# A change to a kernel

A Trainium2 kernel in raw Bass. Each change is traced through the code before it is run; then its result is given, and at the end why.

## The inputs

From the reference program:

~~~python
kernel_name = 'mk_seq_preln_d1_jaxref_r8_8492e7'
~~~

The reference program's inputs, by name, type and shape:

~~~text
L0_attn_x: float32 [2, 1024, 128]
L0_attn_h_filter: float32 [4, 128]
L0_attn_g_filter: float32 [4, 128]
L0_attn_h_synth: float32 [4, 128]
L0_attn_g_synth: float32 [4, 128]
L0_attn_norm_gamma: float32 [128]
L0_attn_norm_beta: float32 [128]
L0_ffn_gate_w: float32 [16, 128]
L0_ffn_up_w: float32 [16, 512, 128]
L0_ffn_up_b: float32 [16, 512]
L0_ffn_gw: float32 [16, 512, 128]
L0_ffn_gb: float32 [16, 512]
L0_ffn_down_w: float32 [16, 128, 512]
L0_ffn_down_b: float32 [16, 128]
L0_ffn_sh_gate_w: float32 [256, 128]
L0_ffn_sh_up_w: float32 [256, 128]
L0_ffn_sh_down_w: float32 [128, 256]
~~~

## The kernel

This version passes the check below. Parts that the changes do not touch are left out, as marked.

~~~python
from contextlib import ExitStack
import concourse.bass as bass
from concourse import mybir
ALU = mybir.AluOpType
ACT = mybir.ActivationFunctionType
AX = mybir.AxisListType
F32 = mybir.dt.float32
F16 = mybir.dt.float16
BF16 = mybir.dt.bfloat16
I32 = mybir.dt.int32
U32 = mybir.dt.uint32
P = 128
LN_EPS = 1e-5
ATTN_EPS = 1e-6
HEAD = 8
def wavelet_attention_moe(nc, x, packed, weights, shared, down_b, out):
    NB, SEQ, C = x.shape
    TOK = NB * SEQ
    E, _, KINDS, FT, _ = weights.shape
    SHT = shared.shape[1] // KINDS
    CAP = -(-TOK * 2 // E)
    BLK = TOK // 256
    BPB = BLK // NB
    NT = TOK // P
    N1, N2 = SEQ // 2, SEQ // 4
    ROW = C + E
    GBUF = 6
    CH = CAP // P
    BITS = 30
    HI = 16
    h_rows = nc.dram_tensor("h_rows", [TOK, ROW], F32)
    ctx = ExitStack()
    with ctx:
        ctx.enter_context(nc.allow_low_precision(reason="exact integers"))
        def sb(name, shape, dt=F32):
            return ctx.enter_context(nc.sbuf_tensor(name, shape, dt))
        def sem(name):
            return ctx.enter_context(nc.semaphore(name))
        bank = [ctx.enter_context(nc.psum_tensor(f"bank{i}", [P, 512], F32)) for i in range(8)]
        ident = sb("ident", [P, P])
# ... lines 41 to 46 left out
        half_pow = sb("half_pow", [P, NT])
# ... lines 48 to 51 left out
        gamma_bc = consts[:, 160:160 + C]
# ... lines 53 to 57 left out
        diag = sb("diag", [P, 14, P])
        sh_wT = sb("sh_wT", [P, 6, P])
        x_tok = sb("x_tok", [P, NT, C])
        x1 = sb("x1", [P, NT, C])
        hrow = sb("hrow", [P, NT, ROW])
        hT = sb("hT", [P, NT, P])
        wT = sb("wT", [P, E, KINDS, FT, P])
        area = sb("area", [P, 2048 + 4 * 514 + 2 * 516 + 2 * 514 * 2 + 4 * 258])
        at = [0]
        def carve(n, base=None):
            if base is not None:
                at[0] = base
            a = area[:, at[0]:at[0] + n]
            at[0] += n
            return a
        xn_tok = carve(2048, 0).rearrange("p (i c) -> p i c", i=NT)
        xp = carve(4 * 514).rearrange("p (r b n) -> p r b n", r=2, b=NB)
# ... lines 75 to 77 left out
        h2p = carve(2 * 258).rearrange("p (b n) -> p b n", b=NB)
        ap_ = carve(2 * 258).rearrange("p (b n) -> p b n", b=NB)
# ... lines 80 to 98 left out
        SGB = 1024 // CAP
        sgate_e = sgate[:, :, :].rearrange("p t n -> p (t n)").rearrange("p (s n) -> p s n", n=CAP)
        UP_BANKS = [bank[i] for i in (0, 1, 2, 6, 7)]
        def up_bank(q):
            return UP_BANKS[q % len(UP_BANKS)]
        stats = sb("stats", [P, NT, 6])
        small = sb("small", [P, 8, NT])
# ... lines 106 to 116 left out
        s_ident = sem("s_ident")
        s_pool = sem("s_pool")
        s_masks = sem("s_masks")
        s_diag = sem("s_diag")
        s_comb = sem("s_comb")
        s_xb = sem("s_xb")
        s_var = sem("s_var")
        s_rstd = sem("s_rstd")
        s_const = sem("s_const")
        s_shift = sem("s_shift")
        s_pad = sem("s_pad")
        s_xnv = sem("s_xnv")
        s_xna = sem("s_xna")
        s_h1 = sem("s_h1")
        s_h1a = sem("s_h1a")
# ... lines 132 to 136 left out
        s_attnT = sem("s_attnT")
        s_apv = sem("s_apv")
        s_apa = sem("s_apa")
        s_up2h = sem("s_up2h")
        s_up2 = sem("s_up2")
        s_r1v = sem("s_r1v")
        s_r1a = sem("s_r1a")
        s_tn = sem("s_tn")
        s_x1b = sem("s_x1b")
        s_hnv = sem("s_hnv")
        s_hna = sem("s_hna")
        s_xnT = sem("s_xnT")
        s_xp = sem("s_xp")
        s_l1 = sem("s_l1")
        s_l2 = sem("s_l2")
# ... lines 152 to 157 left out
        s_up1 = sem("s_up1")
        s_t = sem("s_t")
        s_hTp = sem("s_hTp")
        s_hT = sem("s_hT")
        s_logit = sem("s_logit")
# ... lines 163 to 200 left out
        h_v = h_rows[:, :].rearrange("(k p r) c -> p k (r c)", p=P, r=2)
        PHASE = ((1, 0), (0, 1), (1, 1), (0, 2))
        TAPS = (((0, 0), (1, 1), (2, 2)), ((3, 1), (4, 2)))
        def tap_sum(f, k):
            return (taps[:, 8 + 4 * f:9 + 4 * f], comb[:, f, 2:3], taps[:, 11 + 4 * f:12 + 4 * f],
                    comb[:, f, 0:1], comb[:, f, 1:2])[k]
        def tiles(b):
            return slice(b * NT // NB, (b + 1) * NT // NB)
        def fill(it, plan):
            for at_step, do in plan.items():
                n, off = divmod(it - at_step, 6)
                if off == 0 and 0 <= n < NT // 4:
                    do(n)
        block = ctx.enter_context(nc.Block())
        @block.sync
        def _(sp):
            def load_x(b):
                sp.dma_start(x_tok[:, tiles(b), :].rearrange("p (k r) c -> p k (r c)", r=2),
                             x_v[:, b * BPB:(b + 1) * BPB, :]).then_inc(s_x[b], 16)
            load_x(0)
            sp.dma_start(consts[:, :], packed).then_inc(s_const, 16)
            load_x(1)
            sp.dma_start(sh_wT[:, :, :], shared).then_inc(s_shw, 16)
            for e in range(E):
                sp.dma_start(wT[:, e, :, :, :], weights[e]).then_inc(s_wT[e], 16)
            for b in range(NB):
                sp.wait_ge(s_hnv, 2 * (b + 1))
                sp.wait_ge(s_hna, 2 * (b + 1))
                sp.wait_ge(s_hrow, 1)
                sp.dma_start(h_v[:, b * BPB:(b + 1) * BPB, :],
                             hrow[:, tiles(b), :].rearrange("p (k r) c -> p k (r c)", r=2)).then_inc(s_hstore, 16)
            sp.dma_start(down_b_bc[:, :, :].rearrange("p e c -> p (e c)"),
                         down_b.rearrange("e c -> (e c)").partition_broadcast(P)).then_inc(s_db_in, 16)
            for n in range(NT // 4):
                sp.wait_ge(s_base, n + 1)
                sp.dma_start(out_v[:, 2 * n:2 * n + 2, :],
                             x1[:, 4 * n:4 * n + 4, :].rearrange("p (k r) c -> p k (r c)", r=2)).then_inc(s_store, 16)
            sp.wait_ge(s_hstore, 16 * NB)
            sp.wait_ge(s_store, 16 * (NT // 4))
            sp.wait_ge(s_scat, 16 * CH * E)
        @block.gpsimd
        def _(pool):
            step = [0]
            def link(ins):
                step[0] += 1
                ins.then_inc(s_pool, 1)
                pool.wait_ge(s_pool, step[0])
# ... lines 248 to 268 left out
            link(pool.affine_select(out=sel_lo[:, :], in_=sel_lo[:, :], compare_op=ALU.is_ge, fill=0.0, base=0,
                                    pattern=[[1, P]], channel_multiplier=-8))
            link(pool.affine_select(out=sel_lo[:, :], in_=sel_lo[:, :], compare_op=ALU.is_ge, fill=0.0, base=7,
                                    pattern=[[-1, P]], channel_multiplier=8))
            pool.iota(token_no[:, :], pattern=[[1, 2], [256, BLK], [0, E]], base=0, channel_multiplier=2,
                      allow_small_or_imprecise_dtypes=True).then_inc(s_masks, 1)
            def rsqrt(n, w):
                pool.wait_ge(s_var, n + 1)
                v = small[:, 5, w]
                link(pool.tensor_scalar(v, v, LN_EPS, None, ALU.add))
                pool.tensor_tensor(small[:, 6, w], v, half_pow[:, w], ALU.pow).then_inc(s_rstd, 1)
            rsqrt(0, tiles(0))
            rsqrt(1, tiles(1))
            pool.wait_ge(s_const, 16)
            pool.wait_ge(s_xp, 4)
            acc, part = h1p[:, 1, 1:N1 + 1], sgate[:, 0, :]
            for k, (r, o) in enumerate(PHASE):
                dst = part if k else acc
                link(pool.tensor_tensor(dst, xp[:, r, 1, o:o + N1], taps[:, 4 + k:5 + k].to_broadcast([P, N1]), ALU.mult))
                if k:
                    ins = pool.tensor_tensor(acc, acc, part, ALU.add)
                    if k < 3:
                        link(ins)
            ins.then_inc(s_h1p, 1)
            pool.wait_ge(s_xnv, NB)
            pool.wait_ge(s_xna, NB)
            pool.tensor_tensor(x_tok[:, :, :], x_tok[:, :, :],
                               beta_bc.unsqueeze(1).to_broadcast([P, NT, C]), ALU.add).then_inc(s_xb, 1)
            for n in range(2, 6):
                rsqrt(n, tiles(n // 2 - 1))
            def gather(e):
                g, k = divmod(e, 8)
                if e >= GBUF:
                    pool.wait_ge(s_eo, CH * (e - GBUF + 1))
                for c in range(CH):
                    pool.indirect_dma_start(out=gath[:, e % GBUF, c, :], out_offset=None, in_=h_rows[:, :],
                                            in_offset=bass.IndirectOffsetOnAxis(ap=rows[:, g, c, k:k + 1], axis=0),
                                            ).then_inc(s_gath[e % GBUF], 16)
            def scatter(e):
                g, k = divmod(e, 8)
                pool.wait_ge(s_eo, CH * (e + 1))
                if e == 0:
                    pool.wait_ge(s_store, 16 * (NT // 4))
                else:
                    pool.wait_ge(s_scat, 16 * CH * e)
                for c in range(CH):
                    pool.indirect_dma_start(out=out_rows, in_=eo[:, e % 2, c, :], in_offset=None,
                                            out_offset=bass.IndirectOffsetOnAxis(ap=rows[:, g, c, k:k + 1], axis=0),
                                            compute_op=ALU.add).then_inc(s_scat, 16)
# ... lines 318 to 325 left out
        def weigh(act, e):
            act.wait_ge(s_eb, e + 1)
            for c in range(CH):
                act.activation(eo[:, e % 2, c, :], eo[:, e % 2, c, :], ACT.Copy,
                               scale=gath[:, e % GBUF, c, C + e:C + e + 1]).then_inc(s_eo, 1)
        @block.scalar
        def _(act):
            def diagonals(first, scales):
                for k, scale in enumerate(scales):
                    last = act.activation(diag[:, first + k, :], ident[:, :], ACT.Copy, scale=scale)
                last.then_inc(s_diag, 1)
            def norm_tiles(n, those, dst, src, sem_done):
                act.wait_ge(s_shift, n)
                for i in those:
                    last = act.activation(dst(i), src(i), ACT.Identity, bias=small[:, 4, i:i + 1],
                                          scale=small[:, 6, i:i + 1])
                    if i % 4 == 3:
                        last.then_inc(sem_done, 1)
            def odd(b):
                return range(b * NT // NB + 1, (b + 1) * NT // NB, 2)
            act.wait_ge(s_ident, 1)
            act.wait_ge(s_const, 16)
            diagonals(0, [taps[:, 4 + k:5 + k] for k in range(4)])
            for b in range(NB):
                norm_tiles(b + 1, odd(b), lambda i: xn_tok[:, i, :], lambda i: x_tok[:, i, :], s_xna)
            act.wait_ge(s_pad, 1)
            for b in range(NB):
                for r in range(2):
                    act.wait_ge(s_xnT, 2 * b + r + 1)
                    act.copy(xp[:, r, b, 1:N1 + 1], bank[2 * b + r][:, :]).then_inc(s_xp, 1)
            act.wait_ge(s_comb, 1)
            diagonals(9, [tap_sum(1, k) for k in range(5)])
            diagonals(4, [tap_sum(0, k) for k in range(5)])
            act.wait_ge(s_h1, 1)
            act.copy(h1p[:, 0, 1:N1 + 1], bank[4][:, :]).then_inc(s_h1a, 1)
            act.wait_ge(s_l2, 1)
            act.activation(expf[:, :], l2f[:, :], ACT.Exp).then_inc(s_exp, 1)
            act.wait_ge(s_qvT, 1)
            act.copy(vT[:, :], bank[6][:, :]).then_inc(s_vT, 1)
            act.wait_ge(s_qvT, 2)
            act.copy(kT[:, :], bank[7][:, :]).then_inc(s_kT, 1)
            act.wait_ge(s_attnT, 2)
            act.copy(ap_[:, 1, 1:N2 + 1], bank[7][:, 0:N2]).then_inc(s_apa, 1)
            for b in range(NB):
                act.wait_ge(s_up2, b + 1)
                act.copy(r1p[:, b, 2:N1 + 2:2], bank[5 + b][:, 0:N2]).then_inc(s_r1a, 1)
            def keep_hT(n):
                act.wait_ge(s_hTp, n + 1)
                act.copy(hT[:, 4 * n:4 * n + 4, :].rearrange("p i t -> p (i t)"), bank[6 + n % 2][:, :]).then_inc(s_hT, 1)
            def psum_t(i):
                return bank[i // 4][:, (i % 4) * P:(i % 4 + 1) * P]
            norm_tiles(3, range(4, 8), lambda i: x1[:, i, :], psum_t, s_tn)
            norm_tiles(4, odd(0), lambda i: hrow[:, i, 0:C], lambda i: x1[:, i, :], s_hna)
            norm_tiles(5, range(12, 16), lambda i: x1[:, i, :], psum_t, s_tn)
            keep_hT(0)
            keep_hT(1)
            norm_tiles(6, odd(1), lambda i: hrow[:, i, 0:C], lambda i: x1[:, i, :], s_hna)
            keep_hT(2)
            keep_hT(3)
            act.wait_ge(s_logit, 1)
            act.activation(sel[:, 0, :], bank[4][:, 0:256], ACT.Sigmoid).then_inc(s_score, 1)
            act.wait_ge(s_score, 1)
            act.copy(hrow[:, :, C:ROW].rearrange("p (k r) e -> p k r e", r=2),
                     sel[:, 0, :].rearrange("p (r e k) -> p k r e", r=2, e=E)).then_inc(s_hrow, 1)
            for n in range(4):
# ... lines 391 to 406 left out
        def _(dve):
            step = [0]
            def link(ins):
                step[0] += 1
                ins.then_inc(s_dve, 1)
                dve.wait_ge(s_dve, step[0])
            def row_stats(src, those):
                for i in those:
                    last = dve.bn_stats(stats[:, i, :], src(i))
                return last
            def norm_small(last, b):
                w = tiles(b)
                link(last)
                m_e, v_e, m_o, v_o = (stats[:, w, k] for k in (1, 2, 4, 5))
                dve.tensor_tensor(small[:, 1, w], m_e, m_o, ALU.subtract)
                dve.tensor_tensor(small[:, 2, w], v_e, v_o, ALU.add)
                link(dve.tensor_tensor(small[:, 0, w], m_e, m_o, ALU.add))
                link(dve.scalar_tensor_tensor(small[:, 3, w], small[:, 1, w], 0.25, small[:, 1, w], ALU.mult, ALU.mult))
                dve.scalar_tensor_tensor(small[:, 5, w], small[:, 2, w], 1.0 / C, small[:, 3, w],
                                         ALU.mult, ALU.add).then_inc(s_var, 1)
            def norm_stats(src, b):
                w = tiles(b)
                norm_small(row_stats(src, range(w.start, w.stop)), b)
            def norm_tiles(n, b, those, dst, src, sem_done=None):
                w = tiles(b)
                dve.wait_ge(s_rstd, n)
                dve.scalar_tensor_tensor(small[:, 4, w], small[:, 0, w], -0.5, small[:, 6, w], ALU.mult,
                                         ALU.mult).then_inc(s_shift, 1)
                dve.wait_ge(s_shift, n)
                for i in those:
                    last = dve.tensor_scalar(dst(i), src(i), small[:, 6, i:i + 1], small[:, 4, i:i + 1], ALU.mult, ALU.add)
                    if sem_done is not None and i % 4 == 2:
                        last.then_inc(sem_done, 1)
                return last
            def even(b):
                return range(b * NT // NB, (b + 1) * NT // NB, 2)
            dve.wait_ge(s_ident, 1)
            dve.tensor_reduce(pick[:, :], ident[:, :].rearrange("p (a e) -> p e a", e=8), AX.X, ALU.add)
            tok = lambda i: x_tok[:, i, :]
            dve.wait_ge(s_x[0], 16)
            norm_stats(tok, 0)
            dve.wait_ge(s_const, 16)
            syn = taps[:, 8:16].rearrange("p (f k) -> p f k", f=2)
            dve.tensor_tensor(comb[:, :, 0:1], syn[:, :, 0:1], syn[:, :, 1:2], ALU.add)
            dve.tensor_tensor(comb[:, :, 1:2], syn[:, :, 2:3], syn[:, :, 3:4], ALU.add)
            dve.tensor_tensor(comb[:, :, 2:3], syn[:, :, 1:2], syn[:, :, 2:3], ALU.add).then_inc(s_comb, 1)
            norm_tiles(1, 0, even(0), lambda i: xn_tok[:, i, :], tok, s_xnv)
            dve.wait_ge(s_x[1], 16)
            norm_stats(tok, 1)
            norm_tiles(2, 1, even(1), lambda i: xn_tok[:, i, :], tok, s_xnv)
            for b in range(NB):
                dve.wait_ge(s_xp, 2 * b + 2)
                dst = l1p[:, b, 1:N1 + 1]
                for k, (r, o) in enumerate(PHASE):
                    src = xp[:, r, b, o:o + N1]
                    if k == 0:
                        ins = dve.tensor_scalar(dst, src, taps[:, 0:1], None, ALU.mult)
                    else:
                        ins = dve.scalar_tensor_tensor(dst, src, taps[:, k:k + 1], dst, ALU.mult, ALU.add)
                    if k < 3:
                        link(ins)
                ins.then_inc(s_l1, 1)
            dve.wait_ge(s_l1, NB)
            def level2(dst, t0):
                link(dve.tensor_scalar(dst, l1p[:, :, 0:N1:2], taps[:, t0:t0 + 1], None, ALU.mult))
                for k in range(1, 4):
                    ins = dve.scalar_tensor_tensor(dst, l1p[:, :, k:k + N1:2], taps[:, t0 + k:t0 + k + 1], dst,
                                                   ALU.mult, ALU.add)
                    if k < 3:
                        link(ins)
                return ins
# ... lines 478 to 485 left out
            for b in range(NB):
                dve.tensor_scalar(kvz[:, b, C:], same8[:, 0:P:HEAD], zsum[:, b:b + 1], None, ALU.mult)
            level2(h2p[:, :, 1:N2 + 1], 4).then_inc(s_h2, 1)
            dve.wait_ge(s_kv, 1)
            dve.tensor_tensor(kvz[:, :, 0:C], bank[6][:, 0:256].rearrange("p (b n) -> p b n", b=NB),
                              same8[:, :].unsqueeze(1).to_broadcast([P, NB, P]), ALU.mult).then_inc(s_kvm, 1)
            dve.wait_ge(s_nd, 1)
            nd = [bank[6 + b][:, 0:2 * (C + 16)].rearrange("p (t c) -> p t c", t=2) for b in range(NB)]
# ... lines 494 to 496 left out
            for b in range(NB):
                dve.tensor_tensor(attn_tok[:, b, :, :].rearrange("p t (h d) -> p t h d", d=HEAD),
                                  nd[b][:, :, 0:C].rearrange("p t (h d) -> p t h d", d=HEAD),
                                  rden[:, b, :, :].unsqueeze(3).to_broadcast([P, N2 // P, C // HEAD, HEAD]),
                                  ALU.mult).then_inc(s_attn, 1)
            dve.wait_ge(s_attnT, 1)
            dve.tensor_copy(ap_[:, 0, 1:N2 + 1], bank[6][:, 0:N2]).then_inc(s_apv, 1)
            dve.wait_ge(s_up2h, 1)
            for b in range(NB):
                dve.wait_ge((s_apv, s_apa)[b], 1)
                dst = r1p[:, b, 1:N1 + 1:2]
                for k, o in TAPS[0]:
                    ins = dve.scalar_tensor_tensor(dst, ap_[:, b, o:o + N2], tap_sum(0, k),
                                                   dst if k else bank[4][:, b * N2:(b + 1) * N2], ALU.mult, ALU.add)
                    if k < 2:
                        link(ins)
                ins.then_inc(s_r1v, 1)
            def psum_t(i):
                return bank[i // 4][:, (i % 4) * P:(i % 4 + 1) * P]
            def stats_t(b):
                for n in (2 * b, 2 * b + 1):
                    dve.wait_ge(s_up1, n + 1)
                    last = row_stats(psum_t, range(4 * n, 4 * n + 4))
                norm_small(last, b)
            def block_out(b):
                last = norm_tiles(3 + 2 * b, b, range(8 * b, 8 * b + 4), lambda i: x1[:, i, :], psum_t)
                link(last)
                dve.wait_ge(s_tn, b + 1)
                if b == 0:
                    dve.wait_ge(s_xb, 1)
                w = tiles(b)
                link(dve.tensor_tensor(x1[:, w, :], x1[:, w, :], gamma_bc.unsqueeze(1).to_broadcast([P, NT // NB, C]), ALU.mult))
                dve.tensor_tensor(x1[:, w, :], x1[:, w, :], x_tok[:, w, :], ALU.add).then_inc(s_x1b, 1)
                dve.wait_ge(s_x1b, b + 1)
                norm_stats(lambda i: x1[:, i, :], b)
            def features(b):
                norm_tiles(4 + 2 * b, b, even(b), lambda i: hrow[:, i, 0:C], lambda i: x1[:, i, :], s_hnv)
            stats_t(0)
            block_out(0)
            stats_t(1)
            features(0)
            block_out(1)
            features(1)
            dve.wait_ge(s_scT, 1)
            link(dve.tensor_copy(score2[:, :].rearrange("p (t r) -> p r t", r=2),
                                 bank[5][:, 0:256].rearrange("p (r t) -> p r t", r=2)))
            thr, cand, inc = ibits[:, 0:1], ibits[:, 1:2], ibits[:, 2:3]
            dve.memset(thr, 0)
            link(dve.memset(cand, 1 << (BITS - 1)))
            def shared_hid(n, t):
                dve.wait_ge(s_shsil, SHT * n + t + 1)
                dve.wait_ge(s_shu, SHT * n + t + 1)
                if n:
                    dve.wait_ge(s_shout, n)
                dve.tensor_tensor(sh_hid[:, t, :], bank[2 + t][:, :], sgate[:, t, :], ALU.mult).then_inc(s_shhid, 1)
            def shared_add(n):
                dve.wait_ge(s_shout, n + 1)
                dve.tensor_tensor(x1[:, 4 * n:4 * n + 4, :].rearrange("p i c -> p (i c)"), bank[4][:, :],
                                  x1[:, 4 * n:4 * n + 4, :].rearrange("p i c -> p (i c)"), ALU.add).then_inc(s_base, 1)
            for it in range(BITS):
                bit = BITS - 1 - it
# ... lines 558 to 574 left out
            link(dve.scalar_tensor_tensor(eq, scan, rneed[:, :], eq, ALU.is_le, ALU.mult))
            dve.scalar_tensor_tensor(chosen, eq, 1.0, gt, ALU.mult, ALU.add, accum_out=cnt[:, 3:4]).then_inc(s_cnt, 1)
            dve.wait_ge(s_cnt, BITS + 2)
            link(dve.tensor_tensor_scan(scan, chosen, chosen, 0.0, ALU.add, ALU.max))
            dve.wait_ge(s_tot, BITS + 2)
            dve.scalar_tensor_tensor(pos, scan, bank[5][:, 511:512], chosen, ALU.add, ALU.mult).then_inc(s_pos, 1)
            dve.wait_ge(s_posT, 1)
            link(dve.tensor_scalar(slot_i[:, 0, :].rearrange("p (r k e) -> p r k e", r=2, k=BLK),
# ... lines 583 to 592 left out
            dve.tensor_tensor(one_lo[:, :, :, :], one_lo[:, :, :, :],
                              token_no[:, :].rearrange("p (n e) -> p n e", e=8).unsqueeze(2).to_broadcast([P, 32, HI, 8]),
                              ALU.mult).then_inc(s_hot, 1)
            dve.wait_ge(s_tab, 1)
            link(dve.tensor_tensor(ext[:, :].rearrange("p (b e) -> p b e", e=8),
# ... lines 598 to 608 left out
            def keep_x(e):
                dve.wait_ge(s_xsT, e + 1)
                if e >= 2:
                    dve.wait_ge(s_gu, FT * (e - 1))
                dve.tensor_copy(xselT[:, e % 2, :], bank[5][:, 0:CAP]).then_inc(s_xs, 1)
            def add_bias(e):
                dve.wait_ge(s_dn, e + 1)
                if e >= 2:
                    dve.wait_ge(s_scat, 16 * CH * (e - 1))
                dve.tensor_tensor(eo[:, e % 2, :, :], bank[3 + e % 2][:, 0:CAP].rearrange("p (c d) -> p c d", c=CH),
                                  down_b_bc[:, e, :].unsqueeze(1).to_broadcast([P, CH, C]), ALU.add).then_inc(s_eb, 1)
            dve.wait_ge(s_db_in, 16)
            keep_x(0)
            for q in range(E * FT):
# ... lines 623 to 626 left out
                dve.scalar_tensor_tensor(hidden[:, e % 2, j, :], up_bank(q)[:, 0:CAP], biasT[:, 0, j, e:e + 1],
                                         sgate_e[:, q % SGB, :], ALU.add, ALU.mult).then_inc(s_hid, 1)
                if j == 1 and e > 0:
                    add_bias(e - 1)
                if j == 2 and e + 1 < E:
                    keep_x(e + 1)
            add_bias(E - 1)
        @block.tensor
        def _(pe):
            pe.wait_ge(s_ident, 1)
            for b in range(NB):
                for r in range(2):
                    pe.wait_ge((s_xnv, s_xna)[r], 2 * b + 2)
                    for k in range(BPB):
                        last = pe.transpose(bank[2 * b + r][:, k * P:(k + 1) * P], xn_tok[:, 2 * (b * BPB + k) + r, :],
                                            ident[:, :])
                    last.then_inc(s_xnT, 1)
            pe.wait_ge(s_diag, 1)
            pe.wait_ge(s_xp, 2)
            for k, (r, o) in enumerate(PHASE):
                last = pe.matmul(bank[4][:, :], diag[:, k, :], xp[:, r, 0, o:o + N1], start=(k == 0), stop=(k == 3))
            last.then_inc(s_h1, 1)
            def place(n, t):
                blk, par = divmod(4 * n + t, 2)
                return blk // BPB, par, (blk % BPB) * P, bank[n][:, t * P:(t + 1) * P]
            def add_xn(n):
                pe.wait_ge(s_xp, 2 * (n // 2) + 2)
                for t in range(4):
                    b, par, m0, dst = place(n, t)
                    pe.matmul(dst, xp[:, par, b, m0 + 1:m0 + 1 + P], ident[:, :], start=(t == 0), stop=False,
                              skip_group_check=True)
            def synth(n, those, band, d0):
                for t in those:
                    b, par, m0, dst = place(n, t)
                    for k, o in TAPS[par]:
                        last = pe.matmul(dst, band[:, b, m0 + o:m0 + o + P], diag[:, d0 + k, :], start=False,
                                         stop=(d0 == 4 and o == 2), skip_group_check=True)
                return last
            def synth2_high(n, those=range(4)):
                if n // 2 == 0:
                    pe.wait_ge(s_h1a, 1)
                else:
                    pe.wait_ge(s_h1p, 1)
                pe.wait_ge(s_diag, 2)
                synth(n, those, h1p, 9)
            def synth2_low(n):
                pe.wait_ge(s_diag, 3)
                pe.wait_ge(s_r1v, n // 2 + 1)
                pe.wait_ge(s_r1a, n // 2 + 1)
                synth(n, range(4), r1p, 4).then_inc(s_up1, 1)
            add_xn(0)
            add_xn(1)
# ... lines 679 to 705 left out
            pe.wait_ge(s_h2, 1)
            for k, o in TAPS[0]:
                last = pe.matmul(bank[4][:, :], diag[:, 9 + k, :], h2p[:, :, o:o + N2], start=(k == 0), stop=(o == 2))
            last.then_inc(s_up2h, 1)
            for b in range(NB):
                pe.wait_ge(s_attn, b + 1)
                for t in range(2):
                    last = pe.transpose(bank[6 + b][:, t * P:(t + 1) * P], attn_tok[:, b, t, :], ident[:, :])
                last.then_inc(s_attnT, 1)
            pe.wait_ge(s_diag, 3)
            for b in range(NB):
                if b:
                    pe.wait_ge(s_apv, 1)
                for k, o in TAPS[1]:
                    pe.matmul(bank[5 + b][:, 0:N2], diag[:, 9 + k, :], h2p[:, b, o:o + N2], start=(k == 3), stop=False,
                              skip_group_check=True)
                pe.wait_ge((s_apv, s_apa)[b], 1)
                for k, o in TAPS[1]:
                    last = pe.matmul(bank[5 + b][:, 0:N2], diag[:, 4 + k, :], ap_[:, b, o:o + N2], start=False,
                                     stop=(o == 2), skip_group_check=True)
                last.then_inc(s_up2, 1)
            synth2_low(0)
            synth2_high(1, (2, 3))
            synth2_low(1)
            for n in (2, 3):
                synth2_high(n)
                synth2_low(n)
            def features_T(n):
                pe.wait_ge(s_hnv, n + 1)
                pe.wait_ge(s_hna, n + 1)
                if n >= 2:
                    pe.wait_ge(s_hT, n - 1)
                for t in range(4):
                    last = pe.transpose(bank[6 + n % 2][:, t * P:(t + 1) * P], hrow[:, 4 * n + t, 0:C], ident[:, :])
                last.then_inc(s_hTp, 1)
            def router(n):
                pe.wait_ge(s_hT, n + 1)
                for i in range(4 * n, 4 * n + 4):
                    blk, par = divmod(i, 2)
                    o = par * P + blk
                    last = pe.matmul(bank[4][:, o:par * P + P:BLK], hT[:, i, :], gate_wT, start=True, stop=True)
                return last
            features_T(0)
            features_T(1)
            router(0)
            router(1)
            features_T(2)
            features_T(3)
            router(2)
            router(3).then_inc(s_logit, 1)
            pe.wait_ge(s_score, 1)
            for r in range(2):
                last = pe.transpose(bank[5][:, r * P:(r + 1) * P], sel[:, 0, r * P:(r + 1) * P], ident[:, :])
            last.then_inc(s_scT, 1)
            pe.wait_ge(s_masks, 1)
            def count(n, *pairs):
                pe.wait_ge(s_cnt, n)
                for k, (mask, col) in enumerate(pairs):
                    last = pe.matmul(bank[5][:, 511:512], mask[:, :], cnt[:, col:col + 1], start=(k == 0),
                                     stop=(k == len(pairs) - 1))
                last.then_inc(s_tot, 1)
            def shared_up(n, t, kind):
                if n:
                    pe.wait_ge(s_shhid, SHT * (n - 1) + t + 1)
                rhs = hT[:, 4 * n:4 * n + 4, :].rearrange("p i t -> p (i t)")
                pe.matmul(bank[2 * kind + t][:, :], sh_wT[:, 2 * kind + t, :], rhs, start=True,
                          stop=True).then_inc((s_shg, s_shu)[kind], 1)
            def shared_down(n, half):
                if half == 0:
                    pe.wait_ge(s_shhid, SHT * (n + 1))
                    if n:
                        pe.wait_ge(s_base, n)
                for t in (2 * half, 2 * half + 1):
                    for k in range(SHT):
                        last = pe.matmul(bank[4][:, t * P:(t + 1) * P], sh_hid[:, k, t * P:(t + 1) * P], sh_wT[:, 4 + k, :],
                                         start=(k == 0), stop=(k == SHT - 1))
                if half:
                    last.then_inc(s_shout, 1)
# ... lines 784 to 807 left out
            pe.wait_ge(s_itTe, 1)
            pe.matmul(bank[5][:, 256:512], sel_lo[:, :], itabT[:, :], start=True, stop=True).then_inc(s_spread, 1)
            def turn_x(e):
                pe.wait_ge(s_gath[e % GBUF], 16 * CH * (e // GBUF + 1))
                if e == 0:
                    pe.wait_ge(s_rows, 1)
                else:
                    pe.wait_ge(s_xs, e)
                for c in range(CH):
                    last = pe.transpose(bank[5][:, c * P:(c + 1) * P], gath[:, e % GBUF, c, 0:C], ident[:, :])
                last.then_inc(s_xsT, 1)
            LAG = 3
            def down(q):
                e, j = divmod(q, FT)
                pe.wait_ge(s_hid, q + 1)
                if j == 0 and e >= 2:
                    pe.wait_ge(s_eb, e - 1)
                for c in range(CH):
                    last = pe.matmul(bank[3 + e % 2][:, c * P:(c + 1) * P], hidden[:, e % 2, j, c * P:(c + 1) * P],
                                     wT[:, e, 2, j, :], start=(j == 0 and c == 0), stop=(j == FT - 1),
                                     skip_group_check=True)
                if j == FT - 1:
                    last.then_inc(s_dn, 1)
            pe.wait_ge(s_base, 4)
            turn_x(0)
            for q in range(E * FT):
                e, j = divmod(q, FT)
                if j == 0:
                    pe.wait_ge(s_wT[e], 16)
                    pe.wait_ge(s_xs, e + 1)
                if q >= len(UP_BANKS):
                    pe.wait_ge(s_hid, q - len(UP_BANKS) + 1)
                pe.matmul(up_bank(q)[:, 0:CAP], wT[:, e, 0, j, :], xselT[:, e % 2, :], start=True, stop=True)
                pe.matmul(up_bank(q)[:, CAP:2 * CAP], wT[:, e, 1, j, :], xselT[:, e % 2, :], start=True,
                          stop=True).then_inc(s_gu, 1)
                if q >= LAG:
                    down(q - LAG)
# ... lines 845 to 848 left out
_OUTS = [((2, 1024, 128), 'float32')]
def _laid_out(inputs):
# ... lines 851 to 854 left out
    E, F, D = ffn("up_w").shape
# ... lines 856 to 868 left out
def kernel(**inputs):
# ... lines 870 to 875 left out
    for name, a in _laid_out(inputs).items():
        arrays[f"in_{name}_dram"] = a
        args.append(nc.dram_tensor(f"in_{name}_dram", a.shape, _mybir.dt.from_np(a.dtype), kind="ExternalInput").ap())
    for i, (shape, dtype) in enumerate(_OUTS):
        dt = _mybir.dt.from_np(_np.dtype(dtype))
        args.append(nc.dram_tensor(f"out_{i}_dram", shape, dt, kind="ExternalOutput").ap())
# ... lines 882 to 885 left out
~~~

## The check

Each version is built for the chip and then run in the instruction-level simulator with its race detector on. The run must end, and the outputs must be finite and agree with the reference within bounds. A version can fail by a data race, a semaphore race, a deadlock, NaN or inf, wrong values, a read of memory that it has not written, or a refusal by the build. The simulator fills memory that was never written with NaN and refuses most reads of bytes that still belong to an earlier tile. The race detector takes semaphore waits and drains, with what follows from them, as order. Queue order serves between TensorE's matmuls and transposes, except in the row-tile case below; on another engine it does not order a compute instruction's write after an earlier compute instruction's read, whatever the distance. It also counts as data races, when nothing orders them, two engines on one PSUM bank and 32-partition quadrant, reads included; two matmuls from different row tiles of one tiling mode into one bank and quadrant; and two Pool instructions in which different Q7 cores both read or both write the same 16 partitions, the cores being counted from each operand's start partition. A wait on an engine's compute instruction covers its earlier compute instructions. Most reads of SBUF or PSUM bytes last written under another tensor's name are refused, padding included.

## Change 1, to the kernel above

~~~diff
--- before.py
+++ after.py
@@ -120,7 +120,6 @@
         s_diag = sem("s_diag")
         s_comb = sem("s_comb")
         s_xb = sem("s_xb")
-        s_var = sem("s_var")
         s_rstd = sem("s_rstd")
         s_const = sem("s_const")
         s_shift = sem("s_shift")
@@ -141,7 +140,9 @@
         s_up2 = sem("s_up2")
         s_r1v = sem("s_r1v")
         s_r1a = sem("s_r1a")
-        s_tn = sem("s_tn")
+        s_stats = sem("s_stats")
+        s_centred = sem("s_centred")
+        s_mean = sem("s_mean")
         s_x1b = sem("s_x1b")
         s_hnv = sem("s_hnv")
         s_hna = sem("s_hna")
@@ -204,6 +205,13 @@
         def tap_sum(f, k):
             return (taps[:, 8 + 4 * f:9 + 4 * f], comb[:, f, 2:3], taps[:, 11 + 4 * f:12 + 4 * f],
                     comb[:, f, 0:1], comb[:, f, 1:2])[k]
+        NORMS = [("x", 0), ("x", 1), ("t", 0), ("t", 1), ("x1", 0), ("t", 2), ("x1", 1), ("t", 3), ("x1", 2), ("x1", 3)]
+        def norm_no(kind, g):
+            return NORMS.index((kind, g)) + 1
+        def shift_no(kind, g):
+            return sum(k != "t" for k, _ in NORMS[:norm_no(kind, g)])
+        def group(g):
+            return slice(4 * g, 4 * g + 4)
         def tiles(b):
             return slice(b * NT // NB, (b + 1) * NT // NB)
         def fill(it, plan):
@@ -272,13 +280,26 @@
                                     pattern=[[-1, P]], channel_multiplier=8))
             pool.iota(token_no[:, :], pattern=[[1, 2], [256, BLK], [0, E]], base=0, channel_multiplier=2,
                       allow_small_or_imprecise_dtypes=True).then_inc(s_masks, 1)
-            def rsqrt(n, w):
-                pool.wait_ge(s_var, n + 1)
-                v = small[:, 5, w]
-                link(pool.tensor_scalar(v, v, LN_EPS, None, ALU.add))
-                pool.tensor_tensor(small[:, 6, w], v, half_pow[:, w], ALU.pow).then_inc(s_rstd, 1)
-            rsqrt(0, tiles(0))
-            rsqrt(1, tiles(1))
+            def norm_scale(n):
+                kind, g = NORMS[n - 1]
+                w = tiles(g) if kind == "x" else group(g)
+                mean_e, m2_e, mean_o, m2_o = (stats[:, w, k] for k in (1, 2, 4, 5))
+                neg_mean, half, var, rstd, shift = (small[:, k, w] for k in range(5))
+                pool.wait_ge(s_stats, n)
+                pool.tensor_tensor(half, mean_e, mean_o, ALU.subtract)
+                pool.tensor_tensor(var, m2_e, m2_o, ALU.add)
+                link(pool.tensor_tensor(neg_mean, mean_e, mean_o, ALU.add))
+                pool.tensor_scalar(neg_mean, neg_mean, -0.5, None, ALU.mult).then_inc(s_mean, 1)
+                pool.tensor_scalar(half, half, 0.5, None, ALU.mult)
+                link(pool.tensor_scalar(var, var, 1.0 / C, LN_EPS, ALU.mult, ALU.add))
+                link(pool.tensor_tensor(half, half, half, ALU.mult))
+                link(pool.tensor_tensor(var, var, half, ALU.add))
+                pool.tensor_tensor(rstd, var, half_pow[:, w], ALU.pow).then_inc(s_rstd, 1)
+                if kind != "t":
+                    pool.wait_ge(s_rstd, n)
+                    pool.tensor_tensor(shift, neg_mean, rstd, ALU.mult).then_inc(s_shift, 1)
+            norm_scale(1)
+            norm_scale(2)
             pool.wait_ge(s_const, 16)
             pool.wait_ge(s_xp, 4)
             acc, part = h1p[:, 1, 1:N1 + 1], sgate[:, 0, :]
@@ -294,8 +315,8 @@
             pool.wait_ge(s_xna, NB)
             pool.tensor_tensor(x_tok[:, :, :], x_tok[:, :, :],
                                beta_bc.unsqueeze(1).to_broadcast([P, NT, C]), ALU.add).then_inc(s_xb, 1)
-            for n in range(2, 6):
-                rsqrt(n, tiles(n // 2 - 1))
+            for n in range(3, len(NORMS) + 1):
+                norm_scale(n)
             def gather(e):
                 g, k = divmod(e, 8)
                 if e >= GBUF:
@@ -334,25 +355,28 @@
                 for k, scale in enumerate(scales):
                     last = act.activation(diag[:, first + k, :], ident[:, :], ACT.Copy, scale=scale)
                 last.then_inc(s_diag, 1)
-            def norm_tiles(n, those, dst, src, sem_done):
-                act.wait_ge(s_shift, n)
+            def norm_tiles(those, dst, src):
                 for i in those:
                     last = act.activation(dst(i), src(i), ACT.Identity, bias=small[:, 4, i:i + 1],
-                                          scale=small[:, 6, i:i + 1])
-                    if i % 4 == 3:
-                        last.then_inc(sem_done, 1)
-            def odd(b):
-                return range(b * NT // NB + 1, (b + 1) * NT // NB, 2)
+                                          scale=small[:, 3, i:i + 1])
+                return last
+            def norm_x(b):
+                act.wait_ge(s_shift, b + 1)
+                norm_tiles(range(8 * b + 1, 8 * b + 8, 2), lambda i: xn_tok[:, i, :],
+                           lambda i: x_tok[:, i, :]).then_inc(s_xna, 1)
+            def keep_xp(b, r):
+                act.wait_ge(s_xnT, 2 * b + r + 1)
+                act.copy(xp[:, r, b, 1:N1 + 1], bank[2 * b + r][:, :]).then_inc(s_xp, 1)
             act.wait_ge(s_ident, 1)
             act.wait_ge(s_const, 16)
             diagonals(0, [taps[:, 4 + k:5 + k] for k in range(4)])
-            for b in range(NB):
-                norm_tiles(b + 1, odd(b), lambda i: xn_tok[:, i, :], lambda i: x_tok[:, i, :], s_xna)
+            norm_x(0)
             act.wait_ge(s_pad, 1)
-            for b in range(NB):
-                for r in range(2):
-                    act.wait_ge(s_xnT, 2 * b + r + 1)
-                    act.copy(xp[:, r, b, 1:N1 + 1], bank[2 * b + r][:, :]).then_inc(s_xp, 1)
+            keep_xp(0, 0)
+            keep_xp(0, 1)
+            norm_x(1)
+            keep_xp(1, 0)
+            keep_xp(1, 1)
             act.wait_ge(s_comb, 1)
             diagonals(9, [tap_sum(1, k) for k in range(5)])
             diagonals(4, [tap_sum(0, k) for k in range(5)])
@@ -369,19 +393,11 @@
             for b in range(NB):
                 act.wait_ge(s_up2, b + 1)
                 act.copy(r1p[:, b, 2:N1 + 2:2], bank[5 + b][:, 0:N2]).then_inc(s_r1a, 1)
-            def keep_hT(n):
-                act.wait_ge(s_hTp, n + 1)
-                act.copy(hT[:, 4 * n:4 * n + 4, :].rearrange("p i t -> p (i t)"), bank[6 + n % 2][:, :]).then_inc(s_hT, 1)
-            def psum_t(i):
-                return bank[i // 4][:, (i % 4) * P:(i % 4 + 1) * P]
-            norm_tiles(3, range(4, 8), lambda i: x1[:, i, :], psum_t, s_tn)
-            norm_tiles(4, odd(0), lambda i: hrow[:, i, 0:C], lambda i: x1[:, i, :], s_hna)
-            norm_tiles(5, range(12, 16), lambda i: x1[:, i, :], psum_t, s_tn)
-            keep_hT(0)
-            keep_hT(1)
-            norm_tiles(6, odd(1), lambda i: hrow[:, i, 0:C], lambda i: x1[:, i, :], s_hna)
-            keep_hT(2)
-            keep_hT(3)
+            for g in range(NT // 4):
+                act.wait_ge(s_shift, shift_no("x1", g))
+                norm_tiles((4 * g + 2, 4 * g + 3), lambda i: hrow[:, i, 0:C], lambda i: x1[:, i, :]).then_inc(s_hna, 1)
+                act.wait_ge(s_hTp, g + 1)
+                act.copy(hT[:, group(g), :].rearrange("p i t -> p (i t)"), bank[6 + g % 2][:, :]).then_inc(s_hT, 1)
             act.wait_ge(s_logit, 1)
             act.activation(sel[:, 0, :], bank[4][:, 0:256], ACT.Sigmoid).then_inc(s_score, 1)
             act.wait_ge(s_score, 1)
@@ -413,47 +429,26 @@
             def row_stats(src, those):
                 for i in those:
                     last = dve.bn_stats(stats[:, i, :], src(i))
+                last.then_inc(s_stats, 1)
+            def norm_tiles(those, dst, src):
+                for i in those:
+                    last = dve.tensor_scalar(dst(i), src(i), small[:, 3, i:i + 1], small[:, 4, i:i + 1], ALU.mult, ALU.add)
                 return last
-            def norm_small(last, b):
-                w = tiles(b)
-                link(last)
-                m_e, v_e, m_o, v_o = (stats[:, w, k] for k in (1, 2, 4, 5))
-                dve.tensor_tensor(small[:, 1, w], m_e, m_o, ALU.subtract)
-                dve.tensor_tensor(small[:, 2, w], v_e, v_o, ALU.add)
-                link(dve.tensor_tensor(small[:, 0, w], m_e, m_o, ALU.add))
-                link(dve.scalar_tensor_tensor(small[:, 3, w], small[:, 1, w], 0.25, small[:, 1, w], ALU.mult, ALU.mult))
-                dve.scalar_tensor_tensor(small[:, 5, w], small[:, 2, w], 1.0 / C, small[:, 3, w],
-                                         ALU.mult, ALU.add).then_inc(s_var, 1)
-            def norm_stats(src, b):
-                w = tiles(b)
-                norm_small(row_stats(src, range(w.start, w.stop)), b)
-            def norm_tiles(n, b, those, dst, src, sem_done=None):
-                w = tiles(b)
-                dve.wait_ge(s_rstd, n)
-                dve.scalar_tensor_tensor(small[:, 4, w], small[:, 0, w], -0.5, small[:, 6, w], ALU.mult,
-                                         ALU.mult).then_inc(s_shift, 1)
-                dve.wait_ge(s_shift, n)
-                for i in those:
-                    last = dve.tensor_scalar(dst(i), src(i), small[:, 6, i:i + 1], small[:, 4, i:i + 1], ALU.mult, ALU.add)
-                    if sem_done is not None and i % 4 == 2:
-                        last.then_inc(sem_done, 1)
-                return last
-            def even(b):
-                return range(b * NT // NB, (b + 1) * NT // NB, 2)
             dve.wait_ge(s_ident, 1)
             dve.tensor_reduce(pick[:, :], ident[:, :].rearrange("p (a e) -> p e a", e=8), AX.X, ALU.add)
             tok = lambda i: x_tok[:, i, :]
             dve.wait_ge(s_x[0], 16)
-            norm_stats(tok, 0)
+            row_stats(tok, range(0, 8))
             dve.wait_ge(s_const, 16)
             syn = taps[:, 8:16].rearrange("p (f k) -> p f k", f=2)
             dve.tensor_tensor(comb[:, :, 0:1], syn[:, :, 0:1], syn[:, :, 1:2], ALU.add)
             dve.tensor_tensor(comb[:, :, 1:2], syn[:, :, 2:3], syn[:, :, 3:4], ALU.add)
             dve.tensor_tensor(comb[:, :, 2:3], syn[:, :, 1:2], syn[:, :, 2:3], ALU.add).then_inc(s_comb, 1)
-            norm_tiles(1, 0, even(0), lambda i: xn_tok[:, i, :], tok, s_xnv)
             dve.wait_ge(s_x[1], 16)
-            norm_stats(tok, 1)
-            norm_tiles(2, 1, even(1), lambda i: xn_tok[:, i, :], tok, s_xnv)
+            row_stats(tok, range(8, 16))
+            for b in range(NB):
+                dve.wait_ge(s_shift, b + 1)
+                norm_tiles(range(8 * b, 8 * b + 8, 2), lambda i: xn_tok[:, i, :], tok).then_inc(s_xnv, 1)
             for b in range(NB):
                 dve.wait_ge(s_xp, 2 * b + 2)
                 dst = l1p[:, b, 1:N1 + 1]
@@ -513,30 +508,41 @@
                 ins.then_inc(s_r1v, 1)
             def psum_t(i):
                 return bank[i // 4][:, (i % 4) * P:(i % 4 + 1) * P]
-            def stats_t(b):
-                for n in (2 * b, 2 * b + 1):
-                    dve.wait_ge(s_up1, n + 1)
-                    last = row_stats(psum_t, range(4 * n, 4 * n + 4))
-                norm_small(last, b)
-            def block_out(b):
-                last = norm_tiles(3 + 2 * b, b, range(8 * b, 8 * b + 4), lambda i: x1[:, i, :], psum_t)
-                link(last)
-                dve.wait_ge(s_tn, b + 1)
-                if b == 0:
+            def x1_t(i):
+                return x1[:, i, :]
+            def stats_of_sum(g):
+                dve.wait_ge(s_up1, g + 1)
+                row_stats(psum_t, range(4 * g, 4 * g + 4))
+            def centre(g):
+                dve.wait_ge(s_mean, norm_no("t", g))
+                for i in range(4 * g, 4 * g + 4):
+                    last = dve.scalar_tensor_tensor(x1_t(i), psum_t(i), small[:, 0, i:i + 1], gamma_bc, ALU.add, ALU.mult)
+                last.then_inc(s_centred, 1)
+            def block_out(g):
+                if g == 0:
                     dve.wait_ge(s_xb, 1)
-                w = tiles(b)
-                link(dve.tensor_tensor(x1[:, w, :], x1[:, w, :], gamma_bc.unsqueeze(1).to_broadcast([P, NT // NB, C]), ALU.mult))
-                dve.tensor_tensor(x1[:, w, :], x1[:, w, :], x_tok[:, w, :], ALU.add).then_inc(s_x1b, 1)
-                dve.wait_ge(s_x1b, b + 1)
-                norm_stats(lambda i: x1[:, i, :], b)
-            def features(b):
-                norm_tiles(4 + 2 * b, b, even(b), lambda i: hrow[:, i, 0:C], lambda i: x1[:, i, :], s_hnv)
-            stats_t(0)
-            block_out(0)
-            stats_t(1)
-            features(0)
-            block_out(1)
-            features(1)
+                dve.wait_ge(s_centred, g + 1)
+                dve.wait_ge(s_rstd, norm_no("t", g))
+                for i in range(4 * g, 4 * g + 4):
+                    last = dve.scalar_tensor_tensor(x1_t(i), x1_t(i), small[:, 3, i:i + 1], x_tok[:, i, :], ALU.mult, ALU.add)
+                last.then_inc(s_x1b, 1)
+            def features(g):
+                dve.wait_ge(s_shift, shift_no("x1", g))
+                norm_tiles((4 * g, 4 * g + 1), lambda i: hrow[:, i, 0:C], x1_t).then_inc(s_hnv, 1)
+            LAST = NT // 4 - 1
+            stats_of_sum(0)
+            centre(0)
+            for g in range(LAST + 1):
+                block_out(g)
+                if g < LAST:
+                    stats_of_sum(g + 1)
+                dve.wait_ge(s_x1b, g + 1)
+                row_stats(x1_t, range(4 * g, 4 * g + 4))
+                if g:
+                    features(g - 1)
+                if g < LAST:
+                    centre(g + 1)
+            features(LAST)
             dve.wait_ge(s_scT, 1)
             link(dve.tensor_copy(score2[:, :].rearrange("p (t r) -> p r t", r=2),
                                  bank[5][:, 0:256].rearrange("p (r t) -> p r t", r=2)))
@@ -634,9 +640,13 @@
         @block.tensor
         def _(pe):
             pe.wait_ge(s_ident, 1)
+            def stay_warm(n, spare):
+                for _ in range(n):
+                    pe.matmul(spare[:, 0:P], ident[:, :], ident[:, :], start=True, stop=True)
+            stay_warm(18, bank[7])
             for b in range(NB):
                 for r in range(2):
-                    pe.wait_ge((s_xnv, s_xna)[r], 2 * b + 2)
+                    pe.wait_ge((s_xnv, s_xna)[r], b + 1)
                     for k in range(BPB):
                         last = pe.transpose(bank[2 * b + r][:, k * P:(k + 1) * P], xn_tok[:, 2 * (b * BPB + k) + r, :],
                                             ident[:, :])
@@ -712,19 +722,19 @@
                 for t in range(2):
                     last = pe.transpose(bank[6 + b][:, t * P:(t + 1) * P], attn_tok[:, b, t, :], ident[:, :])
                 last.then_inc(s_attnT, 1)
+            def synth1_odd(b, band, d0):
+                for k, o in TAPS[1]:
+                    last = pe.matmul(bank[5 + b][:, 0:N2], diag[:, d0 + k, :], band[:, b, o:o + N2],
+                                     start=(d0 == 9 and k == 3), stop=(d0 == 4 and o == 2), skip_group_check=True)
+                return last
+            synth1_odd(0, h2p, 9)
             pe.wait_ge(s_diag, 3)
-            for b in range(NB):
-                if b:
-                    pe.wait_ge(s_apv, 1)
-                for k, o in TAPS[1]:
-                    pe.matmul(bank[5 + b][:, 0:N2], diag[:, 9 + k, :], h2p[:, b, o:o + N2], start=(k == 3), stop=False,
-                              skip_group_check=True)
-                pe.wait_ge((s_apv, s_apa)[b], 1)
-                for k, o in TAPS[1]:
-                    last = pe.matmul(bank[5 + b][:, 0:N2], diag[:, 4 + k, :], ap_[:, b, o:o + N2], start=False,
-                                     stop=(o == 2), skip_group_check=True)
-                last.then_inc(s_up2, 1)
+            pe.wait_ge(s_apv, 1)
+            synth1_odd(0, ap_, 4).then_inc(s_up2, 1)
+            synth1_odd(1, h2p, 9)
             synth2_low(0)
+            pe.wait_ge(s_apa, 1)
+            synth1_odd(1, ap_, 4).then_inc(s_up2, 1)
             synth2_high(1, (2, 3))
             synth2_low(1)
             for n in (2, 3):
@@ -745,14 +755,11 @@
                     o = par * P + blk
                     last = pe.matmul(bank[4][:, o:par * P + P:BLK], hT[:, i, :], gate_wT, start=True, stop=True)
                 return last
-            features_T(0)
-            features_T(1)
-            router(0)
-            router(1)
-            features_T(2)
-            features_T(3)
-            router(2)
-            router(3).then_inc(s_logit, 1)
+            for g in range(NT // 4):
+                stay_warm(4, bank[5])
+                features_T(g)
+                last = router(g)
+            last.then_inc(s_logit, 1)
             pe.wait_ge(s_score, 1)
             for r in range(2):
                 last = pe.transpose(bank[5][:, r * P:(r + 1) * P], sel[:, 0, r * P:(r + 1) * P], ident[:, :])
@@ -829,6 +836,7 @@
                 if j == FT - 1:
                     last.then_inc(s_dn, 1)
             pe.wait_ge(s_base, 4)
+            stay_warm(16, bank[0])
             turn_x(0)
             for q in range(E * FT):
                 e, j = divmod(q, FT)
~~~

### Trace

1. Hunks in order.
- Semaphores: `s_var` and `s_tn` go; `s_stats`, `s_centred`, `s_mean` arrive.
- Helpers `NORMS`, `norm_no`, `shift_no`, `group`.
- Pool: `rsqrt` becomes `norm_scale`, reading `stats`, writing `small` rows 0..4 and incrementing `s_mean`, `s_rstd`, `s_shift`; ten calls.
- ACT: `norm_x` and `keep_xp` interleave; tail works per group of four tiles (`hrow`, `hT`, banks 6 and 7).
- DVE: statistics only, then `centre`, `block_out`, `features` per group (banks 0..3, `x1`, `hrow`).
- PE: `stay_warm` on banks 7, 5, 0; transposes wait for `b + 1`; `synth1_odd` split with `synth2_low(0)` between its parts; router interleaved.

2. Does the order of `s_stats` increments match `NORMS`? DVE emits x0 and x1, then `stats_of_sum(0)` gives t0. At g=0 come t1, x1_0; g=1: t2, x1_1; g=2: t3, x1_2; g=3: x1_3. The list reads x0, x1, t0, t1, x1_0, t2, x1_1, t3, x1_2, x1_3, so the ten entries agree. `shift_no("x1", g)` counts non-t entries: 3, 4, 5, 6. `norm_no("t", g)` gives 3, 4, 6, 8. `s_mean` and `s_rstd` rise once per norm.

3. Hazards inside `norm_scale` on Pool. `half` and `var` are issued without `link`, then `link(neg_mean)` waits; a wait on an engine's compute instruction covers its earlier compute instructions. The in-place `neg_mean` and `half` scalings are followed by a linked `var` scaling, then linked square, linked add, then `pow`. `pool.wait_ge(s_rstd, n)` precedes the shift product. Every read after write has a wait between. The Trainium skill's GPSIMD engine page requires such a wait where a different core wrote the bytes; here all operands start at partition 0 and waits exist anyway.

4. Arithmetic: variance is (m2_e+m2_o)/C + (0.5(mean_e-mean_o))² + eps, equal to the old 0.25 form. neg_mean is -0.5 times the sum. `centre` gives (t - mean)*gamma and `block_out` multiplies by rstd and adds x+beta, the old result reordered. All of `small` and `stats` are SBUF, legal for Pool; `centre` has one PSUM tensor input, `psum_t(i)`, plus SBUF `gamma_bc`.

5. Can Pool overwrite `small` while it is still read? Norm 3 rewrites columns 0..3. The x readers are DVE and ACT normalisations; Pool passed `wait_ge(s_xnv, NB)` and `wait_ge(s_xna, NB)`, now one increment per batch, so 2 means all sixteen tiles. Norm 5 rewrites columns 0..3, which `centre(0)` and `block_out(0)` read; `s_stats` 5 is on a DVE instruction after both. Norm 7 relates to group 1 the same way. After x1_g nobody rewrites group g, so ACT's reads of rows 3 and 4 are safe.

6. Can DVE overwrite `stats` while Pool reads? t0 writes come after DVE waits for `s_shift` 2, hence after norms 1 and 2. x1_0 writes columns 0..3 after `block_out(0)` waited for `s_rstd` 3, which follows norm 3's reads. t1 touches columns 4..7, last read by norm 1. For g=3, x1_3 follows `s_rstd` 8. Closed.

7. `x1`: `centre(g)` writes, `wait_ge(s_centred, g + 1)` precedes the in-place `block_out`, `wait_ge(s_x1b, g + 1)` precedes `row_stats`, and `features(g)` follows a Pool shift depending on it. ACT reads tiles 4g+2, 4g+3 after the same shift. `x_tok` with beta is covered by `s_xb` at g=0. Later `shared_add` writes come through `s_shout`, which follows PE's waits on both feature semaphores.

8. ACT front: `keep_xp(0, *)` now stands before `norm_x(1)`. Is there a cycle? PE at b=0 needs `s_xnv` 1 and `s_xna` 1. DVE reaches its first norm after x1-batch statistics, which need only the load. `s_pad`'s increment is in unprinted lines; no printed engine increments it, so its place before the Pool norms is not shown. DVE's `l1p` start on `s_xp` 2 no longer implies that ACT finished `norm_x(1)`; `l1p` is carved in omitted lines between printed neighbours without a shown base reset, and PE's b=1 transposes of `xn_tok` were unordered with it before as well, so overlap is not indicated.

9. PE synthesis. `synth1_odd(0, h2p, 9)` writes bank 5 before `s_diag` 3. Diagonals 9..13 were already consumed by the preceding bank 4 matmuls, so the missing wait concerns only diagonals 4..8, used after it. Bank 6 is read by DVE's copy into `ap_`; `wait_ge(s_apv, 1)` now precedes `synth1_odd(1, h2p, 9)`. Its start flag is at k=3, d0=9 only; the later ap_ matmuls accumulate. `synth2_low(0)` between writes bank 0 only, so bank 6's bits are undisturbed.

10. Does `synth2_low(0)` hang before the second `s_up2`? It wants `s_r1v` 1 and `s_r1a` 1. ACT passes `s_attnT` 2, copies bank 7, then needs `s_up2` 1, already issued. DVE's b=0 part needs `s_up2h` and `s_apv`. Both arrive. DVE b=1 needs `s_apa` and ACT b=1 needs `s_up2` 2, which follow without DVE's later work. No cycle.

11. Banks of the added matmuls. `stay_warm(18, bank[7])`: after `s_ident`, no other engine has touched bank 7 in printed code. `stay_warm(4, bank[5])`: ACT's read of bank 5 is `s_r1a` 1, awaited in `synth2_low(0)`; the next reader of bank 5 waits for `s_scT`. `stay_warm(16, bank[0])`: `s_base` 4 implies `s_shout` 4, `s_shhid` 8 and so `s_shsil` 8, after ACT's gate reads. The 128 columns fit one bank, with a start flag and no open group.

12. Tail: `features_T(2)` overwrites bank 6 after `s_hT` 1; g=3 bank 7 after `s_hT` 2. Router(0) writes bank 4; DVE's reads ended by `s_r1v` 2, awaited by `synth2_low(2)`. ACT at g waits `s_hTp` g+1, which needs `features(g)` on DVE; DVE needs only `s_up1`, Pool and itself. No loop. SP waits 2 and 4 on `s_hnv`/`s_hna`, matching four increments. Banks 0..3 are rewritten by shared work only after DVE's centre reads, through `s_hnv` 4.

13. Front PSUM: `add_xn(n)` keeps its `s_xp` waits of 2 and 4, and the order of the four copies is unchanged, so each bank is drained first. DVE reads bank g only after `s_up1` g+1, while PE is on bank g+1 or beyond.

14. Weighing: no fault follows from the printed lines. The riskiest new access is Pool's rewrite of `small` for group g between DVE's uses; it is closed by `pool.wait_ge(s_stats, n)`, whose increment follows `block_out(g)`. The forecast is a pass, with the omitted carves and `s_pad` lines as the residual risk.

Verdict before the run: it passes the check (chance of passing: 87 in 100).

### Result

The version passed the check.

## Why change 1 passed

A near version failed with a data race:

~~~text
RaceCondition: Single-core race (core 0)
READ(x1) without proper synchronization with prior op WRITE(x1) which is DVE instruction #67, but this READ is only synchronized with DVE instructions through #66.
Prior Instruction I-976 : DVE TensorScalarPtr wait:S[s_mean]>=3 out=[dt.float32@x1_set:[[2048, 128], [1, 128]]] in=[dt.float32@bank0_set:[[512, 128], [1, 128]], dt.float32@small_set:[[128, 128], [1, 1]], dt.float32@consts_set+160:[[416, 128], [1, 128]]] op0=AluOpType.add reverse0=False op1=AluOpType.mult reverse1=False apply_transpose=False is_tensor_scalar_addr=False is_scalar_tensor_tensor=True is_tensor_tensor_scan=False negate_second_output=False 
[cut]
~~~

From that version to this one:

~~~diff
--- before.py
+++ after.py
@@ -142,4 +142,5 @@
         s_r1a = sem("s_r1a")
         s_stats = sem("s_stats")
+        s_centred = sem("s_centred")
         s_mean = sem("s_mean")
         s_x1b = sem("s_x1b")
@@ -516,8 +517,10 @@
                 dve.wait_ge(s_mean, norm_no("t", g))
                 for i in range(4 * g, 4 * g + 4):
-                    dve.scalar_tensor_tensor(x1_t(i), psum_t(i), small[:, 0, i:i + 1], gamma_bc, ALU.add, ALU.mult)
+                    last = dve.scalar_tensor_tensor(x1_t(i), psum_t(i), small[:, 0, i:i + 1], gamma_bc, ALU.add, ALU.mult)
+                last.then_inc(s_centred, 1)
             def block_out(g):
                 if g == 0:
                     dve.wait_ge(s_xb, 1)
+                dve.wait_ge(s_centred, g + 1)
                 dve.wait_ge(s_rstd, norm_no("t", g))
                 for i in range(4 * g, 4 * g + 4):
~~~

The weakest place is DVE's in-place use of `x1`. `centre(g)` writes four tiles from PSUM, and `block_out(g)` soon reads them back on the same engine. For every g, 0 included, the two calls are adjacent. `last.then_inc(s_centred, 1)` sits on the fourth write, and `dve.wait_ge(s_centred, g + 1)` precedes the reads. A wait on an engine's compute instruction covers its earlier compute instructions, so all four tiles are ordered.

The near version lacks only these lines and the semaphore. Its `block_out` still waits for `s_rstd`, but Pool raises that after `s_stats`, whose increment precedes `centre`. The message fits: the write is DVE #67, with `wait:S[s_mean]>=3`, output `x1` and input `bank0`, so it is tile 0 of `centre(0)`. The read is synchronized only through #66. The reading instruction is cut off; likely it is the first one in `block_out(0)`.

The earlier kernel had `link(last)` after its normalisation, and `s_tn` for ACT's tiles.

The deciding rule, that queue order gives DVE no read-after-write safety, is in the message and in the Trainium skill's "VectorE: DVE Perf Modes" page, which measured stale same-engine reads on trn2. This pair on a chip: not run.

The trace in hindsight. The forecast was right. Step 7 decided it, by naming `wait_ge(s_centred, g + 1)` before the in-place read.

Step 9 is false in "Diagonals 9..13 were already consumed by the preceding bank 4 matmuls". Those matmuls loop over `TAPS[0]`, k = 0, 1, 2, and read diagonals 9, 10 and 11. `synth1_odd(0, h2p, 9)` reads 12 and 13. They are safe because ACT's second `s_diag` increment is on diagonal 13, and `synth2_high` waits for 2; the call that puts this wait earlier is likely among the left-out lines.

Step 8 rested on left-out carves and the unprinted `s_pad` increment. The pass settles both doubts for the simulator.

To carry over. When a change splits a DVE computation into a write of a buffer and a later in-place read, check for a wait on the increment of the write or of a later DVE compute instruction, or for an explicit drain; a wait on another engine's result that was triggered before the write does not cover it.
